# Layer-0 power attention: causal masking and fourth powers redistributed between the Vector and Pool engines, with the Tensor-engine job order adjusted

A Trainium2 kernel in raw Bass, reviewed for correctness before it was run.

## The reference

~~~python
import numpy as np
import jax
import jax.numpy as jnp
def _softmax(x, axis=-1):
    return jax.nn.softmax(x, axis=axis)
def _gelu(x):
    return jax.nn.gelu(x, approximate=True)
def _silu(x):
    return jax.nn.silu(x)
def _sigmoid(x):
    return jax.nn.sigmoid(x)
def _layernorm(x, axis=-1, eps=1e-05):
    m = jnp.mean(x, axis=axis, keepdims=True)
    v = jnp.var(x, axis=axis, keepdims=True)
    return (x - m) / jnp.sqrt(v + eps)
def _scatter_add(tgt, idx, src, axis=0):
    return tgt.at[idx].add(src)
def _segment_sum(src, seg, n):
    return jax.ops.segment_sum(src, seg, n)
kernel_name = 'mk_seq_postln_d2_jaxref_r8_158de6'
def setup_inputs(seed: int=0):
    np.random.seed(seed)
    _w = jnp.asarray
    def _L0_attn_setup():
        import jax, jax.numpy as jnp
        import numpy as np
        N_HEAD = 16
        POWER = 4
        key = jax.random.key(seed)
        k0, k1, k2 = jax.random.split(key, 3)
        B, T, C = (2, 256, 128)
        x = jax.random.normal(k0, (B, T, C), dtype=jnp.float32)
        W_attn = jax.random.normal(k1, (C, 3 * C), dtype=jnp.float32) * 0.02
        b_attn = jnp.zeros((3 * C,), dtype=jnp.float32)
        W_proj = jax.random.normal(k2, (C, C), dtype=jnp.float32) * 0.02
        b_proj = jnp.zeros((C,), dtype=jnp.float32)
        score_gain = jnp.asarray(4.0, dtype=jnp.float32)
        return {'x': x, 'W_attn': W_attn, 'b_attn': b_attn, 'W_proj': W_proj, 'b_proj': b_proj, 'score_gain': score_gain}
    _L0_attn_in = _L0_attn_setup()
    def _L0_ffn_setup():
        import jax, jax.numpy as jnp
        import numpy as np
        E = 16
        F_C = 2.0
        D = 128
        I = 4 * D
        IS = 2 * D
        B, S = (4, 128)
        key = jax.random.key(seed)
        ks = jax.random.split(key, 8)
        w = 0.02
        return {'hidden_states': jax.random.normal(ks[0], (B, S, D), dtype=jnp.float32), 'gate_w': jax.random.normal(ks[1], (E, D), dtype=jnp.float32) * w, 'Wg': jax.random.normal(ks[2], (E, I, D), dtype=jnp.float32) * w, 'Wu': jax.random.normal(ks[3], (E, I, D), dtype=jnp.float32) * w, 'Wd': jax.random.normal(ks[4], (E, D, I), dtype=jnp.float32) * w, 'Sg': jax.random.normal(ks[5], (IS, D), dtype=jnp.float32) * w, 'Su': jax.random.normal(ks[6], (IS, D), dtype=jnp.float32) * w, 'Sd': jax.random.normal(ks[7], (D, IS), dtype=jnp.float32) * w}
    _L0_ffn_in = _L0_ffn_setup()
    def _L1_attn_setup():
        import math
        import jax, jax.numpy as jnp
        import numpy as np
        D_MODEL = 128
        N_HEADS = 16
        D_K = D_MODEL // N_HEADS
        D_C = 32
        B, S = (2, 256)
        key = jax.random.key(seed)
        ks = jax.random.split(key, 7)
        sd = lambda fan_in: 1.0 / math.sqrt(fan_in)
        return {'x': jax.random.normal(ks[0], (B, S, D_MODEL), dtype=jnp.float32), 'W_dq': jax.random.uniform(ks[1], (D_MODEL, D_C), minval=-sd(D_MODEL), maxval=sd(D_MODEL), dtype=jnp.float32), 'W_uq': jax.random.uniform(ks[2], (D_C, N_HEADS * D_K), minval=-sd(D_C), maxval=sd(D_C), dtype=jnp.float32), 'W_dkv': jax.random.uniform(ks[3], (D_MODEL, D_C), minval=-sd(D_MODEL), maxval=sd(D_MODEL), dtype=jnp.float32), 'W_uk': jax.random.uniform(ks[4], (D_C, N_HEADS * D_K), minval=-sd(D_C), maxval=sd(D_C), dtype=jnp.float32), 'W_uv': jax.random.uniform(ks[5], (D_C, N_HEADS * D_K), minval=-sd(D_C), maxval=sd(D_C), dtype=jnp.float32), 'W_o': jax.random.uniform(ks[6], (N_HEADS * D_K, D_MODEL), minval=-sd(N_HEADS * D_K), maxval=sd(N_HEADS * D_K), dtype=jnp.float32)}
    _L1_attn_in = _L1_attn_setup()
    def _L1_ffn_setup():
        import jax, jax.numpy as jnp
        import numpy as np
        B, S, D, F, E, K = (4, 256, 128, 256, 8, 2)
        key = jax.random.key(seed)
        k0, k1, k2, k3, k4 = jax.random.split(key, 5)
        sD = 1.0 / np.sqrt(D).astype(np.float32)
        sF = 1.0 / np.sqrt(F).astype(np.float32)
        return {'hidden_states': jax.random.normal(k0, (B, S, D), jnp.float32), 'Wg': jax.random.normal(k1, (D, E), jnp.float32) * sD, 'W1': jax.random.normal(k2, (E, D, F), jnp.float32) * sD, 'W3': jax.random.normal(k3, (E, D, F), jnp.float32) * sD, 'W2': jax.random.normal(k4, (E, F, D), jnp.float32) * sF}
    _L1_ffn_in = _L1_ffn_setup()
    _d = {'L0_attn_x': _L0_attn_in['x'], 'L0_attn_W_attn': _L0_attn_in['W_attn'], 'L0_attn_b_attn': _L0_attn_in['b_attn'], 'L0_attn_W_proj': _L0_attn_in['W_proj'], 'L0_attn_b_proj': _L0_attn_in['b_proj'], 'L0_attn_score_gain': _L0_attn_in['score_gain'], 'L0_ffn_gate_w': _L0_ffn_in['gate_w'], 'L0_ffn_Wg': _L0_ffn_in['Wg'], 'L0_ffn_Wu': _L0_ffn_in['Wu'], 'L0_ffn_Wd': _L0_ffn_in['Wd'], 'L0_ffn_Sg': _L0_ffn_in['Sg'], 'L0_ffn_Su': _L0_ffn_in['Su'], 'L0_ffn_Sd': _L0_ffn_in['Sd'], 'L1_attn_W_dq': _L1_attn_in['W_dq'], 'L1_attn_W_uq': _L1_attn_in['W_uq'], 'L1_attn_W_dkv': _L1_attn_in['W_dkv'], 'L1_attn_W_uk': _L1_attn_in['W_uk'], 'L1_attn_W_uv': _L1_attn_in['W_uv'], 'L1_attn_W_o': _L1_attn_in['W_o'], 'L1_ffn_Wg': _L1_ffn_in['Wg'], 'L1_ffn_W1': _L1_ffn_in['W1'], 'L1_ffn_W3': _L1_ffn_in['W3'], 'L1_ffn_W2': _L1_ffn_in['W2']}
    _x0 = _d['L0_attn_x']
    _d['L0_attn_x'] = jax.random.normal(jax.random.fold_in(jax.random.key(seed), 1), (2, 1024, 128), dtype=_x0.dtype)
    del _x0
    return _d
def reference(L0_attn_x, L0_attn_W_attn, L0_attn_b_attn, L0_attn_W_proj, L0_attn_b_proj, L0_attn_score_gain, L0_ffn_gate_w, L0_ffn_Wg, L0_ffn_Wu, L0_ffn_Wd, L0_ffn_Sg, L0_ffn_Su, L0_ffn_Sd, L1_attn_W_dq, L1_attn_W_uq, L1_attn_W_dkv, L1_attn_W_uk, L1_attn_W_uv, L1_attn_W_o, L1_ffn_Wg, L1_ffn_W1, L1_ffn_W3, L1_ffn_W2):
    def _L0_attn_ref(x, W_attn, b_attn, W_proj, b_proj, score_gain):
        import jax, jax.numpy as jnp
        import numpy as np
        N_HEAD = 16
        POWER = 4
        B, T, C = x.shape
        H = N_HEAD
        D = C // H
        qkv = x @ W_attn + b_attn
        q, k, v = jnp.split(qkv, 3, axis=-1)
        to_heads = lambda t: t.reshape(B, T, H, D).transpose(0, 2, 1, 3)
        q, k, v = (to_heads(q), to_heads(k), to_heads(v))
        s = jnp.einsum('bhtd,bhsd->bhts', q, k)
        s = s - s.mean(axis=-1, keepdims=True)
        mad = jnp.abs(s).mean(axis=-1, keepdims=True) + 1e-06
        s = s / mad * score_gain
        causal = jnp.tril(jnp.ones((T, T), dtype=bool))
        s = jnp.where(causal[None, None], s, jnp.asarray(-1000.0, s.dtype))
        r = jnp.maximum(s, 0.0) ** POWER
        att = r / (r.sum(axis=-1, keepdims=True) + 1e-06)
        y = jnp.einsum('bhts,bhsd->bhtd', att, v)
        y = y.transpose(0, 2, 1, 3).reshape(B, T, C)
        return y @ W_proj + b_proj
    def _L0_ffn_ref(hidden_states, gate_w, Wg, Wu, Wd, Sg, Su, Sd):
        import jax, jax.numpy as jnp
        import numpy as np
        E = 16
        F_C = 2.0
        D = 128
        I = 4 * D
        IS = 2 * D
        B, S = (4, 128)
        b, s, d = hidden_states.shape
        T = b * s
        C = int(T * F_C / E)
        flat_x = hidden_states.reshape(T, d)
        logits = flat_x @ gate_w.T
        scores = jax.nn.softmax(logits, axis=-1).T
        topk_weight, topk_idx = jax.lax.top_k(scores, C)
        xg = flat_x[topk_idx]
        g = jnp.einsum('ecd,eid->eci', xg, Wg)
        u = jnp.einsum('ecd,eid->eci', xg, Wu)
        h = jax.nn.gelu(g, approximate=False) * u
        eo = jnp.einsum('eci,edi->ecd', h, Wd)
        eo = eo * topk_weight[..., None]
        flat_out = jnp.zeros_like(flat_x).at[topk_idx.reshape(-1)].add(eo.reshape(-1, d))
        out = flat_out.reshape(b, s, d)
        sg = hidden_states @ Sg.T
        su = hidden_states @ Su.T
        shared = jax.nn.gelu(sg, approximate=False) * su @ Sd.T
        return out + shared
    def _L1_attn_ref(x, W_dq, W_uq, W_dkv, W_uk, W_uv, W_o):
        import math
        import jax, jax.numpy as jnp
        import numpy as np
        D_MODEL = 128
        N_HEADS = 16
        D_K = D_MODEL // N_HEADS
        D_C = 32
        B, S = (2, 256)
        Bx, Sx, _ = x.shape
        c_q = x @ W_dq
        Q = (c_q @ W_uq).reshape(Bx, Sx, N_HEADS, D_K)
        c_kv = x @ W_dkv
        K = (c_kv @ W_uk).reshape(Bx, Sx, N_HEADS, D_K)
        V = (c_kv @ W_uv).reshape(Bx, Sx, N_HEADS, D_K)
        scores = jnp.einsum('bqhd,bkhd->bhqk', Q, K) / math.sqrt(D_K)
        causal = jnp.tril(jnp.ones((Sx, Sx), dtype=bool))
        scores = jnp.where(causal, scores, -jnp.inf)
        attn = jax.nn.softmax(scores, axis=-1)
        out = jnp.einsum('bhqk,bkhd->bqhd', attn, V).reshape(Bx, Sx, N_HEADS * D_K)
        return out @ W_o
    def _L1_ffn_ref(hidden_states, Wg, W1, W3, W2):
        import jax, jax.numpy as jnp
        import numpy as np
        B, S, D, F, E, K = (4, 256, 128, 256, 8, 2)
        b, s, d = hidden_states.shape
        e = Wg.shape[1]
        x = hidden_states.reshape(-1, d)
        t = x.shape[0]
        gates = jax.nn.softmax(x @ Wg, axis=-1)
        top_g, top_i = jax.lax.top_k(gates, K)
        top_g = top_g / top_g.sum(axis=-1, keepdims=True)
        w = jnp.zeros((t, e), x.dtype).at[jnp.arange(t)[:, None], top_i].add(top_g)
        gate_h = jax.nn.silu(jnp.einsum('td,edf->etf', x, W1))
        up = jnp.einsum('td,edf->etf', x, W3)
        y = jnp.einsum('etf,efd->etd', gate_h * up, W2)
        out = jnp.einsum('te,etd->td', w, y)
        return out.reshape(b, s, d)
    x = L0_attn_x
    x = _layernorm(x + _L0_attn_ref(x, L0_attn_W_attn, L0_attn_b_attn, L0_attn_W_proj, L0_attn_b_proj, L0_attn_score_gain), axis=-1)
    x = _layernorm(x + _L0_ffn_ref(x, L0_ffn_gate_w, L0_ffn_Wg, L0_ffn_Wu, L0_ffn_Wd, L0_ffn_Sg, L0_ffn_Su, L0_ffn_Sd), axis=-1)
    x = _layernorm(x + _L1_attn_ref(x, L1_attn_W_dq, L1_attn_W_uq, L1_attn_W_dkv, L1_attn_W_uk, L1_attn_W_uv, L1_attn_W_o), axis=-1)
    x = _layernorm(x + _L1_ffn_ref(x, L1_ffn_Wg, L1_ffn_W1, L1_ffn_W3, L1_ffn_W2), axis=-1)
    return x
_drawn_inputs = setup_inputs
def setup_inputs(seed=0):
    import zlib
    import numpy as np
    out = dict(_drawn_inputs(seed))
    spreads = {'L0_attn_b_attn': (0.0, 0.1), 'L0_attn_b_proj': (0.0, 0.1)}
    factors = {'L0_ffn_gate_w': 5.746,
     'L0_ffn_Wg': 7.765,
     'L0_ffn_Wu': 4.384,
     'L0_ffn_Wd': 4.185,
     'L1_attn_W_dq': 3.147,
     'L1_attn_W_uq': 3.197,
     'L1_attn_W_uk': 3.568}
    for name, (base, spread) in spreads.items():
        noise = np.random.default_rng([zlib.crc32(name.encode()), seed]).standard_normal(out[name].shape)
        drawn = base * np.exp(spread * noise) if base else spread * noise
        out[name] = jnp.asarray(drawn.astype(out[name].dtype))
    for name, factor in factors.items():
        out[name] = (out[name] * factor).astype(out[name].dtype)
    return out
~~~

## The kernel before

This version passed the check below.

Parts that the change does not touch are left out, as marked.

~~~python
from contextlib import ExitStack
import concourse.bass as bass
from concourse import mybir
F32 = mybir.dt.float32
BF16 = mybir.dt.bfloat16
F16 = mybir.dt.float16
I32 = mybir.dt.int32
U32 = mybir.dt.uint32
ALU = mybir.AluOpType
ACT = mybir.ActivationFunctionType
AX = mybir.AxisListType
P = 128
B = 2
T = 1024
NT = B * T // P
KT = T // P
H = 16
D = P // H
HQ = 4
NQ = B * H // HQ
BANK = 512
REP = 3
ROWS = REP * REP * D
VW = 32
EPS_LN = 1e-5
STEPS = [(0,)] + [(kt, KT - kt) for kt in range(1, KT // 2)] + [(KT // 2,)]
NS = len(STEPS)
def pieces(s):
    out, at = [], 0
    for kt in STEPS[s]:
        out.append((kt, at, T - kt * P))
        at += T - kt * P
    return out, at
def cut(lo, hi, edges):
    out, at = [], lo
    while at < hi:
        nxt = min(hi, ((at - edges) // BANK + 1) * BANK + edges)
        out.append((at, nxt))
        at = nxt
    return out
def score_cuts(s):
    return [(kt, a, b, kt * P + a - at) for kt, at, n in pieces(s)[0] for a, b in cut(at, at + n, 0)]
def value_cuts(s):
    return [(kt, at + qa - kt * P, qa, qb) for kt, at, n in pieces(s)[0] for qa, qb in cut(kt * P, T, 0)]
def spread(main, extra):
    out, done = [], 0
    for n, item in enumerate(main):
        out.append(item)
        upto = len(extra) * (n + 1) // len(main)
        out += extra[done:upto]
        done = upto
    return out + extra[done:]
TAIL = [(i, hh) for i in range(KT - 1) for hh in range(HQ)]
TAIL_AT = [len(TAIL) * s // NS for s in range(NS + 1)]
def step_jobs(s):
    return spread([("c", hh) for hh in range(HQ)], [("u", n) for n in range(TAIL_AT[s], TAIL_AT[s + 1])])
E0 = 16
I0 = 4 * P
CAP = 2 * B * T // E0
NH = CAP // P
IS = 2 * P
EB = P // E0
XW = P + E0
E1 = 8
TOP = 2
F1 = 2 * P
DC = 32
MROWS = ROWS + REP
NEG = -1e30
CH = B * T // BANK
CT = BANK // P
SCORE_BITS = 30
MAX_JOBS = [((0, CT * 2, 2), [(0, 0, P), (4, BANK, P)]), ((1, CT * 2, 2), [(1, 0, 2 * P), (5, BANK, 2 * P)]),
# ... lines 74 to 76 left out
MAX = [(hh, n) for hh in range(HQ) for n in range(len(MAX_JOBS))]
MAX_AT = [len(MAX) * s // NS for s in range(NS + 1)]
def build(nc, a, out):
    with ExitStack() as whole:
        def sem(name):
            return whole.enter_context(nc.semaphore(name))
        def dram(name, shape, dt):
            return nc.dram_tensor(name, shape, dt, kind="Internal").ap()
        def sb(name, shape, dt, scope=whole):
            return scope.enter_context(nc.sbuf_tensor(name, shape, dt))
# ... lines 87 to 94 left out
        causal_ps = [whole.enter_context(nc.psum_tensor(f"causal_ps{i}", [P, T], F32)) for i in range(2)]
        tail_ps = whole.enter_context(nc.psum_tensor("tail_ps", [P, T], F32))
        acc_ps = whole.enter_context(nc.psum_tensor("acc_ps", [P, T], F32))
        banks = [t[:, h * BANK:(h + 1) * BANK] for t in (causal_ps[0], causal_ps[1], tail_ps, acc_ps)
                 for h in range(2)]
        X = sb("X", [P, NT, P], F32)
        XT = sb("XT", [P, NT * P], F32)
        Y = sb("Y", [P, B, KT, P], F32)
        ident = sb("ident", [P, P], F32)
        Z = sb("Z", [P, NT, P], F32)
# ... lines 105 to 109 left out
        YT = sb("YT", [P, 2, BANK], F32)
        A = ExitStack()
# ... lines 112 to 120 left out
        QS = sb("QS", [P, 2, HQ, T], BF16, A)
        KS = sb("KS", [P, 2, HQ, T], BF16, A)
        VS = sb("VS", [P, 2, KT, HQ * VW], F32, A)
# ... lines 124 to 168 left out
        M = ExitStack()
# ... lines 170 to 175 left out
        S = sb("S", [P, NT, E0], F32, M)
# ... lines 177 to 179 left out
        SC = sb("SC", [P, 2, P], F32, M)
# ... lines 181 to 216 left out
        G = sb("G", [P, 4, NH, XW], F32, M)
        w_tok = sb("w_tok", [P, 4, NH], F32, M)
        GT = sb("GT", [P, 2, CAP], F32, M)
# ... lines 220 to 226 left out
        N = ExitStack()
# ... lines 228 to 230 left out
        QM = sb("QM", [P, 2, HQ, T], BF16, N)
        KM = sb("KM", [P, 2, HQ, T], BF16, N)
        QE = sb("QE", [P, 2, HQ, T], BF16, N)
        KE = sb("KE", [P, 2, HQ, T], BF16, N)
        VE = sb("VE", [P, 2, KT, HQ * VW], F32, N)
        EX = sb("EX", [P, 2, HQ, T], F32, N)
# ... lines 237 to 250 left out
        F = ExitStack()
        gate1 = sb("gate1", [P, E1], F32, F)
        GG = sb("GG", [P, NT, E1], F32, F)
# ... lines 254 to 258 left out
        GW = sb("GW", [P, NT, E1], F32, F)
        WT = sb("WT", [P, E1, NT], F32, F)
# ... lines 261 to 360 left out
        def _(sp):
            sp.dma_start(w_attn[:, :], a["w_attn"]).then_inc(w_in, 16)
            sp.dma_start(XT[:, 0:T], a["xT"][:, 0:T]).then_inc(xT_in[0], 16)
            sp.dma_start(b_cols[:, :], a["b_cols"]).then_inc(w_in, 16)
            sp.dma_start(b_v[:, :], a["b_attn"][2 * P:3 * P].unsqueeze(0).broadcast_to([P, P])).then_inc(w_in, 16)
            sp.dma_start(w_proj[:, :], a["w_proj"]).then_inc(w_in, 16)
            sp.dma_start(YT[:, 0, 0:P], a["b_proj"].unsqueeze(0).broadcast_to([P, P])).then_inc(w_in, 16)
            sp.dma_start(gain[:, :], a["gain"].broadcast_to([P, 1])).then_inc(w_in, 16)
            sp.dma_start(XT[:, T:2 * T], a["xT"][:, T:2 * T]).then_inc(xT_in[1], 16)
            sp.dma_start(X[:, :, :], a["x"].rearrange("(i p) c -> p i c", p=P)).then_inc(x_in, 16)
            for m in range(2 * B):
                b = m // 2
                for n in range(REP):
                    sp.wait_ge(part_done, REP * m + n + 1)
                    dst = k_rows[b * P:(b + 1) * P, :, n, :] if m % 2 else q_rows[b * P:(b + 1) * P, n, :, :]
                    sp.dma_start(dst, pt[n][:, :].unsqueeze(1).broadcast_to([P, REP, T])).then_inc(part_out[n], 16)
                if m % 2:
                    sp.wait_ge(v_sb, b + 1)
# ... lines 379 to 431 left out
            for m in range(2 * B):
                b = m // 2
                for n in range(REP):
                    sp.wait_ge(partE, REP * m + n + 1)
                    dst = k_rows[b * P:(b + 1) * P, :, n, :] if m % 2 else q_rows[b * P:(b + 1) * P, n, :, :]
                    sp.dma_start(dst, ptE[n][:, :].unsqueeze(1).broadcast_to([P, REP, T])).then_inc(partE_out[n], 16)
                if m % 2:
                    sp.wait_ge(vE_sb, b + 1)
# ... lines 440 to 500 left out
        def _(pe):
# ... lines 502 to 520 left out
            def causal(g, par, s, hh):
                at_least(pe, relu_done, HQ * NS * g + HQ * s + hh - 1)
                for kt, c0, c1, q0 in score_cuts(s):
                    mm = pe.matmul(causal_ps[hh % 2][:, c0:c1], KS[0:ROWS, par, hh, kt * P:(kt + 1) * P],
                                   QS[0:ROWS, par, hh, q0:q0 + c1 - c0], start=True, stop=True)
                mm.then_inc(causal_full, 1)
            def tail(g, par, n):
# ... lines 528 to 535 left out
                mm.then_inc(tail_full, 1)
            def sums(g, par, s, powered):
                rp, cuts = (par + s) % 2, value_cuts(s)
                def group(k):
                    kt, c0, qa, qb = cuts[k]
                    if k == 0 and powered:
                        pe.wait_ge(fourth_pool, NS * g + s + 1)
                        pe.wait_ge(fourth_dve, NS * g + s + 1)
                    if k == 0 and not powered:
                        pe.wait_ge(relu_done, HQ * NS * g + HQ * (s + 1))
                        if s == 0:
                            at_least(pe, acc_out, g)
                    for hh in range(HQ):
                        src, w = (R4, VS[:, par, kt, hh * VW:(hh + 1) * VW]) if powered else (R1, sum_sel[:, :])
                        last = powered and kt == STEPS[-2 if qb <= BANK else -1][0]
                        mm = pe.matmul(acc_ps[hh * VW:(hh + 1) * VW, qa:qb], w,
                                       src[:, rp, hh, c0:c0 + qb - qa],
                                       start=(kt == 0 and not powered), stop=last, tile_position=(0, hh * VW))
                    if k == len(cuts) - 1:
                        mm.then_inc(step_summed if powered else relu_summed, 1)
                return [lambda k=k: group(k) for k in range(len(cuts))]
            def turn(g):
                pe.wait_ge(acc_out, g + 1)
                for i in range(KT):
                    mm = pe.transpose(tail_ps[:, i * P:(i + 1) * P], Ysb[:, i * P:(i + 1) * P], ident[:, :])
                mm.then_inc(turned, 1)
            def quad(g, k, par, first=False):
                pe.wait_ge(stack_in[par], 16 * 3 * (k + 1))
                for s in range(NS):
                    if s == 3 and not first:
                        pe.wait_ge(tail_done, len(TAIL) * g + TAIL_AT[3])
                        turn(g - 1)
                    back = []
                    if s != 1 and not (first and s == 0):
                        back += sums(g, par, s - 1, False) if s else sums(g - 1, 1 - par, NS - 1, False)
                    if not (first and s < 2):
                        back += sums(g, par, s - 2, True) if s >= 2 else sums(g - 1, 1 - par, NS - 2 + s, True)
                    jobs = [(lambda kind=kind, n=n: causal(g, par, s, n) if kind == "c" else tail(g, par, n))
                            for kind, n in step_jobs(s)]
                    if s == 1:
                        for job in spread(jobs, back) + sums(g, par, 0, False):
                            job()
                    else:
                        for job in spread(jobs, back):
                            job()
            quad(0, 0, 0, first=True)
            with pe.Fori(0, NQ // 2 - 1) as j:
                quad(2 * j + 1, j, 1)
                quad(2 * j + 2, j + 1, 0)
            quad(NQ - 1, NQ // 2 - 1, 1)
            for job in (sums(NQ - 1, 1, NS - 1, False) + sums(NQ - 1, 1, NS - 2, True)
                        + sums(NQ - 1, 1, NS - 1, True)):
                job()
            pe.wait_ge(tail_done, len(TAIL) * NQ)
            turn(NQ - 1)
            def project(layer):
                pe.wait_ge(e_normed if layer else normed, NQ)
                for n in range(CH + 1):
                    if n < CH:
                        at_least(pe, yt_sb, CH * layer + n - 1)
                        for i in range(CT):
                            t = n * CT + i
                            mm = pe.transpose(banks[n % 2][:, i * P:(i + 1) * P],
                                              Y[:, t // KT, t % KT, :],
                                              ident[:, :])
                        mm.then_inc(yt_full, 1)
                    if n:
                        pe.wait_ge(yt_sb, CH * layer + n)
                        at_least(pe, z_sb, CH * layer + n - 2 if n > 2 else 0)
                        for i in range(CT):
                            mm = pe.matmul(banks[2 + (n - 1) % 2][:, i * P:(i + 1) * P],
# ... lines 607 to 789 left out
            def turn_exp(g):
# ... lines 791 to 793 left out
                mm.then_inc(e_turned, 1)
            def run_all(jobs):
                for job in jobs:
                    job()
# ... lines 798 to 802 left out
            for g in range(2):
# ... lines 804 to 807 left out
                turn_max(g)
            def exp_quad(g, k, par, with_max, first=False):
                pe.wait_ge(exp_in[par], 16 * 4 * (k + 1))
                if with_max:
# ... lines 812 to 821 left out
                if not first:
                    pe.wait_ge(m_sb, g + 3 if with_max else NQ)
                    at_least(pe, e_normed, g - 1)
                    turn_exp(g - 1)
            exp_quad(0, 0, 0, True, first=True)
            exp_quad(1, 0, 1, True)
            with pe.Fori(1, NQ // 2 - 1) as j:
                exp_quad(2 * j, j, 0, True)
                exp_quad(2 * j + 1, j, 1, True)
            exp_quad(NQ - 2, NQ // 2 - 1, 0, False)
            exp_quad(NQ - 1, NQ // 2 - 1, 1, False)
            run_all(exp_sums(NQ - 1, 1, NS - 1))
            pe.wait_ge(e_normed, NQ - 1)
# ... lines 835 to 844 left out
            KF = F1 // P
            def ffn_up(e, k, n, first):
                for m in range(KF):
                    c = CH * KF * e + KF * n + m
                    ring = (KF * n + m) % 2
                    if not (first and n == 0):
                        pe.wait_ge(f_hid, c - 1)
                    for w, o in ((w1, 0), (w3, 1)):
# ... lines 853 to 855 left out
            def ffn_down(e, k, n, first):
                pe.wait_ge(f_hid, CH * KF * e + KF * (n + 1))
                if not (first and n < 2):
                    pe.wait_ge(f_acc, CH * e + n - 1)
                for i in range(CT):
# ... lines 861 to 864 left out
            def ffn_two(e, kk, first):
                for k in range(2):
                    pe.wait_ge(f_win[k], 16 * 3 * (kk + 1))
                    first_k = first and k == 0
                    ffn_up(e + k, k, 0, first_k)
                    for n in range(CH):
                        if n + 1 < CH:
                            ffn_up(e + k, k, n + 1, False)
                        ffn_down(e + k, k, n, first_k)
            ffn_two(0, 0, True)
            with pe.Fori(1, E1 // 2) as j:
                ffn_two(2 * j, j, False)
        @block.scalar
        def _(act):
            for m in range(2 * B):
                for n in range(REP):
                    act.wait_ge(rest_done, REP * m + n + 1)
                    if m > 0:
                        act.wait_ge(part_out[n], 16 * m)
                    act.activation(pt[n][:, :], proj[:, m, :], ACT.Copy).then_inc(part_done, 1)
            def causal(g, par, s, hh):
                rp, width = (par + s) % 2, pieces(s)[1]
                act.wait_ge(causal_full, HQ * NS * g + HQ * s + hh + 1)
                if hh == 0:
                    at_least(act, relu_summed, NS * g + s - 1)
                    at_least(act, square_done, NS * g + s - 1)
                act.activation(R1[:, rp, hh, 0:width], causal_ps[hh % 2][:, 0:width], ACT.Relu).then_inc(relu_done, 1)
            def tail(g, par, n):
                i, hh = TAIL[n]
                if n == 0:
                    at_least(act, normed, g - 1)
                act.wait_ge(tail_full, len(TAIL) * g + n + 1)
                if n > 0 or not isinstance(g, int) or g > 0:
                    act.wait_ge(tail_done, len(TAIL) * g + n)
                act.activation(junk[:, 0:T - (i + 1) * P], tail_ps[:, 0:T - (i + 1) * P], ACT.Relu,
                               accum_out=tails[:, par, i, hh:hh + 1]).then_inc(tail_done, 1)
            def evacuate(g):
                act.wait_ge(step_summed, NS * (g + 1))
                at_least(act, turned, g)
                act.activation(Ysb[:, :], acc_ps[:, :], ACT.Copy).then_inc(acc_out, 1)
            def quad(g, par, first=False):
                for s in range(NS):
                    for kind, n in step_jobs(s):
                        if kind == "c":
                            causal(g, par, s, n)
                        else:
                            tail(g, par, n)
                    if s == 1 and not first:
                        evacuate(g - 1)
            for n in range(REP):
# ... lines 915 to 921 left out
            def project(layer):
                for n in range(CH):
                    act.wait_ge(yt_full, CH * layer + n + 1)
                    at_least(act, out_full, CH * layer + n - 1 if n > 1 else 0)
                    act.activation(YT[:, n % 2, :], banks[n % 2], ACT.Copy).then_inc(yt_sb, 1)
            def deviation(layer):
# ... lines 928 to 944 left out
            def gelu_expert(j, k):
                for m in range(I0 // P):
                    act.wait_ge(up_full, 16 * j + 4 * k + m + 1)
                    if k > 0 or not isinstance(j, int) or j > 0:
                        act.wait_ge(hid_done, 16 * j + 4 * k + m - 3)
                    act.activation(act_e[:, m, :], banks[2 + m][:, 0:CAP], ACT.Gelu).then_inc(gelu_done, 1)
# ... lines 951 to 973 left out
            def exp_evacuate(g):
                act.wait_ge(exp_summed, NS * (g + 1))
                at_least(act, e_turned, g)
                act.activation(Esb[:, :], acc_ps[:, :], ACT.Copy).then_inc(e_out, 1)
            def exp_quad(g, par, first=False):
                for s in range(NS):
                    for hh in range(HQ):
# ... lines 981 to 998 left out
            KF = F1 // P
            def silus(e, first):
                for c in range(CH * KF):
                    act.wait_ge(f_up, CH * KF * e + c + 1)
                    if not (first and c < 2):
                        act.wait_ge(f_hid, CH * KF * e + c - 1)
                    act.activation(act_f[:, c % 2, :], banks[2 * (c % 2)], ACT.Silu).then_inc(f_act, 1)
            silus(0, True)
            with act.Fori(1, E1) as e:
                silus(e, False)
            deviation(3)
        @block.vector
        def _(dve):
            chained = [0]
            def link(ins):
                ins.then_inc(dve_chain, 1)
                chained[0] += 1
                dve.wait_ge(dve_chain, chained[0])
# ... lines 1017 to 1030 left out
            for m in range(2 * B):
                f = proj[:, m, :]
                dve.wait_ge(proj_full, m + 1)
                if m % 2 == 0:
# ... lines 1035 to 1037 left out
                    dve.tensor_scalar(f, f, 1.0, None, ALU.mult).then_inc(rest_done, 1)
                else:
                    dve.tensor_scalar(f, causal_ps[1][:, :], b_cols[:, 1:2], 0.0, ALU.add, ALU.add,
                                      accum_out=gain_tmp[:, :]).then_inc(proj_sb, 1)
                    dve.wait_ge(proj_sb, m + 1)
                    link(dve.tensor_scalar(nrm[:, 0, 0:1], gain_tmp[:, :], -1.0 / T, None, ALU.mult))
                    dve.tensor_scalar(f, f, nrm[:, 0, 0:1], None, ALU.add).then_inc(rest_done, 1)
                for n in range(REP - 1):
                    dve.wait_ge(part_done, REP * m + n + 1)
                    dve.tensor_tensor(f, f, pt[n][:, :], ALU.subtract).then_inc(rest_done, 1)
                if m % 2:
                    b = m // 2
                    dve.wait_ge(v_full, b + 1)
                    at_least(dve, v_out, 16 * (NQ // B) * b)
                    for i in range(KT):
                        ins = dve.tensor_tensor(vx[:, i, :, 0:D],
                                                tail_ps[:, i * P:(i + 1) * P].rearrange("p (h d) -> p h d", d=D),
                                                b_v[:, :].rearrange("p (h d) -> p h d", d=D), ALU.add)
                    ins.then_inc(v_sb, 1)
            dve.wait_ge(v_out, 16 * NQ)
            dve.wait_ge(v_sb, B)
            def square(g, par, s):
                rp, width = (par + s) % 2, pieces(s)[1]
                at_least(dve, step_summed, NS * g + s - 1)
                for h0 in (0, 2):
                    dve.wait_ge(relu_done, HQ * NS * g + HQ * s + h0 + 2)
                    ins = dve.tensor_tensor(R4[:, rp, h0:h0 + 2, 0:width], R1[:, rp, h0:h0 + 2, 0:width],
                                            R1[:, rp, h0:h0 + 2, 0:width], ALU.mult)
                ins.then_inc(square_done, 1)
            def fourth(g, par, s):
                rp, width = (par + s) % 2, pieces(s)[1]
                dve.wait_ge(mask_done, NS * g + s + 1)
                dve.tensor_tensor(R4[:, rp, HQ - 1, 0:width], R4[:, rp, HQ - 1, 0:width],
                                  R4[:, rp, HQ - 1, 0:width], ALU.mult).then_inc(fourth_dve, 1)
            def y_of(k, par):
                heads = slice(HQ * D * k, HQ * D * (k + 1)) if isinstance(k, int) else bass.ds(k * (HQ * D), HQ * D)
                return Y[:, par, :, heads].rearrange("p i (h d) -> p i h d", d=D)
            def before(k, par):
                return (k, 0) if par else (k - 1, 1)
            def normalise(k, par):
                got = tail_ps[:, :].rearrange("p (i h w) -> p i h w", i=KT, w=VW)
                g = 2 * k + par
                sums, z, z2, z4, den, w = [nrm[:, n, :].rearrange("p (i h) -> p i h", h=HQ) for n in range(6)]
                dve.wait_ge(turned, g + 1)
                def then(ins):
                    ins.then_inc(dve_chain, 1)
                    step[0] += 1
                    dve.wait_ge(dve_chain, base + per * g + step[0])
                base, per, step = chained[0], 7, [0]
                then(dve.tensor_tensor(sums, got[:, :, :, D + 1], tails[:, par, :, :], ALU.add))
                then(dve.tensor_scalar(z, sums, 2.0 / T, 1e-6, ALU.mult, ALU.add))
                then(dve.tensor_scalar(z, z, gain_inv[:, 0:1], None, ALU.mult))
                then(dve.tensor_tensor(z2, z, z, ALU.mult))
                then(dve.tensor_tensor(z4, z2, z2, ALU.mult))
                then(dve.scalar_tensor_tensor(den, z4, 1e-6, got[:, :, :, D], ALU.mult, ALU.add))
                then(dve.reciprocal(w, den))
                dve.tensor_tensor(y_of(k, par), got[:, :, :, 0:D],
                                  w.unsqueeze(3).broadcast_to([P, KT, HQ, D]), ALU.mult).then_inc(normed, 1)
            def quad(k, par, first=False):
                g = 2 * k + par
                for s in range(NS):
                    if s == 3 and not first:
                        normalise(*before(k, par))
                    square(g, par, s)
                    if s > 0:
                        fourth(g, par, s - 1)
                    elif not first:
                        fourth(g - 1, 1 - par, NS - 1)
            quad(0, 0, first=True)
            with dve.Fori(0, NQ // 2 - 1) as j:
                quad(j, 1)
                quad(j + 1, 0)
            quad(NQ // 2 - 1, 1)
            fourth(NQ - 1, 1, NS - 1)
            normalise(NQ // 2 - 1, 1)
            chained[0] += 7 * NQ
            def residual(layer):
                for n in range(CH):
                    dve.wait_ge(out_full, CH * layer + n + 1)
                    dve.tensor_tensor(Z[:, n * CT:(n + 1) * CT, :], X[:, n * CT:(n + 1) * CT, :],
                                      banks[2 + n % 2].rearrange("p (i d) -> p i d", d=P), ALU.add).then_inc(z_sb, 1)
            def layer_norm(layer):
                for i in range(NT):
                    dve.bn_stats(stats[:, i, :], Z[:, i, :]).then_inc(ln_stat, 1)
                for i in range(NT):
                    dve.wait_ge(ln_stat, NT * layer + i + 1)
                    ins = dve.bn_aggr(mean_var[:, i, :], stats[:, i, :])
                ins.then_inc(ln_var, 1)
                dve.wait_ge(ln_std, layer + 1)
                dve.reciprocal(spread_sb[:, 1, :], spread_sb[:, 0, :]).then_inc(ln_rec, 1)
                dve.wait_ge(ln_rec, layer + 1)
                dve.wait_ge(ln_var, layer + 1)
                for i in range(NT):
                    ins = dve.tensor_scalar(X[:, i, :], Z[:, i, :], mean_var[:, i, 0:1], spread_sb[:, 1, i:i + 1],
                                            ALU.subtract, ALU.mult)
                ins.then_inc(ln_x, 1)
            dve.wait_ge(res_in, 1)
            residual(0)
# ... lines 1136 to 1139 left out
            link(dve.tensor_reduce(row1[:, :], got, AX.X, ALU.max))
            dve.tensor_tensor(S[:, :, :], got, row1[:, :].unsqueeze(2).broadcast_to([P, NT, E0]),
                              ALU.subtract).then_inc(row_max, 1)
            dve.wait_ge(exps, 1)
            link(dve.tensor_reduce(row2[:, :], S[:, :, :], AX.X, ALU.add))
            link(dve.reciprocal(row3[:, :], row2[:, :]))
            dve.tensor_tensor(S[:, :, :], S[:, :, :], row3[:, :].unsqueeze(2).broadcast_to([P, NT, E0]),
                              ALU.mult).then_inc(probs, 1)
            for n in range(CH):
# ... lines 1149 to 1212 left out
            for q in range(2):
# ... lines 1214 to 1216 left out
                for h in range(NH):
                    ins = dve.tensor_tensor(turned_l[:, q, h, :, :], own_hi[:, :, :],
                                            lists[:, q, h * 8:(h + 1) * 8].unsqueeze(1).broadcast_to([P, 16, 8]),
                                            ALU.mult)
            ins.then_inc(list_sb, 1)
            dve.wait_ge(idx_full, 1)
            dve.tensor_copy(idx[:, :, :].rearrange("p (q e) h -> p q h e", q=2),
# ... lines 1224 to 1239 left out
            def weigh(j, k):
# ... lines 1241 to 1243 left out
                for h in range(NH):
                    ins = dve.tensor_scalar(out_e[:, k % 2, h, :], banks[6 + k % 2][:, h * P:(h + 1) * P],
                                            w_tok[:, k, h:h + 1], None, ALU.mult)
                ins.then_inc(out_sb, 1)
            def four_experts(j):
                take_tokens(j, 0)
# ... lines 1250 to 1291 left out
            def parts_of_max(g, par):
# ... lines 1293 to 1300 left out
                src = tail_ps[0:HQ * KT, 0:P]
                def then(n, ins):
                    ins.then_inc(m_chain, 1)
                    dve.wait_ge(m_chain, 4 * g + n)
                then(1, dve.tensor_copy(mparts[:, 0, :], src))
# ... lines 1306 to 1309 left out
            def exp_normalise(k, par):
# ... lines 1311 to 1316 left out
                dve.tensor_tensor(y_of(k, par), got[:, :, :, 0:D],
                                  d3.unsqueeze(3).broadcast_to([P, KT, HQ, D]), ALU.mult).then_inc(e_normed, 1)
            for g in range(2):
                for n in range(len(MAX)):
                    row_max_of(g, g, n)
                parts_of_max(g, g)
            def max_quad(k, par, first=False):
                g = 2 * k + par
                for n in range(len(MAX)):
# ... lines 1326 to 1346 left out
            link(dve.reciprocal(rowF[:, 2, :], rowF[:, 1, :]))
            link(dve.tensor_tensor(GG[:, :, :], GG[:, :, :], rowF[:, 2, :].unsqueeze(2).broadcast_to([P, NT, E1]), ALU.mult))
            dve.wait_ge(masks0, 6)
            for i0 in range(0, NT, 4):
                mine = GG[:, i0:i0 + 4, :].unsqueeze(3).broadcast_to([P, 4, E1, E1])
                other = GG[:, i0:i0 + 4, :].unsqueeze(2).broadcast_to([P, 4, E1, E1])
                dve.tensor_tensor(cmp_a[:, i0:i0 + 4, :, :], other, mine, ALU.is_gt)
                link(dve.tensor_tensor(cmp_b[:, i0:i0 + 4, :, :], other, mine, ALU.is_equal))
            low = lower[:, :, :].unsqueeze(1).broadcast_to([P, NT, E1, E1])
            link(dve.tensor_tensor(cmp_b[:, :, :, :], cmp_b[:, :, :, :], low, ALU.mult))
            link(dve.tensor_tensor(cmp_a[:, :, :, :], cmp_a[:, :, :, :], cmp_b[:, :, :, :], ALU.add))
# ... lines 1358 to 1361 left out
            link(dve.tensor_tensor(WT[:, :, :], GW[:, :, :].rearrange("p i e -> p e i"),
                                   rowF[:, 1, :].unsqueeze(1).broadcast_to([P, E1, NT]), ALU.mult))
            link(dve.tensor_copy(Z[:, :, :], X[:, :, :]))
            dve.nop().then_inc(f_max, 1)
            KF = F1 // P
            def hidden1(e, n, first):
                for m in range(KF):
                    c = KF * n + m
                    dve.wait_ge(f_act, CH * KF * e + c + 1)
                    if m == 0 and not (first and n < 2):
                        dve.wait_ge(f_y, CH * e + n - 1)
                    dve.tensor_tensor(hid_f[:, n % 2, m, :], act_f[:, c % 2, :], banks[2 * (c % 2) + 1],
                                      ALU.mult).then_inc(f_hid, 1)
            def add_up(e, n, first):
                dve.wait_ge(f_y, CH * e + n + 1)
                if not first:
                    dve.wait_ge(f_acc, CH * e + n - 3)
                for i in range(CT):
                    t = n * CT + i
                    w = WT[:, 0, t:t + 1] if isinstance(e, int) else WT[:, bass.ds(e, 1), t:t + 1].rearrange("p o t -> p (o t)")
                    ins = dve.scalar_tensor_tensor(Z[:, t, :], banks[4 + n % 2][:, i * P:(i + 1) * P], w, Z[:, t, :],
                                                   ALU.mult, ALU.add)
                ins.then_inc(f_acc, 1)
            def expert1(e, first):
                hidden1(e, 0, first)
                for n in range(CH):
                    if n + 1 < CH:
                        hidden1(e, n + 1, first)
                    add_up(e, n, first)
            expert1(0, True)
            with dve.Fori(1, E1) as e:
                expert1(e, False)
            dve.wait_ge(f_acc, CH * E1)
            layer_norm(3)
        @block.gpsimd
        def _(pool):
            pool.wait_ge(consts, 1)
            pool.affine_select(out=ident[:, :], in_=ident[:, :], compare_op=ALU.is_equal, fill=0.0, base=0,
                               pattern=[[-1, P]], channel_multiplier=1).then_inc(consts, 1)
            pool.memset(upto[:, :], 1.0).then_inc(upto_ready, 1)
            pool.wait_ge(upto_ready, 1)
            pool.affine_select(out=upto[:, :], in_=upto[:, :], compare_op=ALU.is_ge, fill=0.0, base=0,
                               pattern=[[1, P]], channel_multiplier=-1).then_inc(upto_ready, 1)
            pool.wait_ge(upto_ready, 2)
            def quad(g, par):
                for s in range(NS):
                    rp, width = (par + s) % 2, pieces(s)[1]
                    pool.wait_ge(square_done, NS * g + s + 1)
                    for kt, at, _ in pieces(s)[0]:
                        ins = pool.tensor_tensor(R4[:, rp, :, at:at + P], R4[:, rp, :, at:at + P],
                                                 upto[:, :].unsqueeze(1).broadcast_to([P, HQ, P]), ALU.mult)
                    ins.then_inc(mask_done, 1)
                    pool.wait_ge(mask_done, NS * g + s + 1)
                    pool.tensor_tensor(R4[:, rp, 0:HQ - 1, 0:width], R4[:, rp, 0:HQ - 1, 0:width],
                                       R4[:, rp, 0:HQ - 1, 0:width], ALU.mult).then_inc(fourth_pool, 1)
            pool.wait_ge(x_in, 16)
            pool.wait_ge(w_in, 16 * 6)
            pool.tensor_tensor(X[:, :, :], X[:, :, :], YT[:, 0, 0:P].unsqueeze(1).broadcast_to([P, NT, P]),
                               ALU.add).then_inc(res_in, 1)
            with pool.Fori(0, NQ // 2) as j:
                quad(2 * j, 0)
                quad(2 * j + 1, 1)
            pool.wait_ge(normed, NQ)
            def link(n, ins):
                ins.then_inc(pool_chain, 1)
                pool.wait_ge(pool_chain, n)
            pool.iota(iota_i[:, :], pattern=[[0, P // E0], [1, E0]], base=0, channel_multiplier=0)
            link(1, pool.memset(same_e[:, :], 0.0))
            for o in range(-(P // E0) + 1, P // E0):
                link(o + 8 + 1, pool.affine_select(out=same_e[:, :], in_=same_e[:, :], compare_op=ALU.not_equal, fill=1.0,
                                                   base=o * E0, pattern=[[-1, P]], channel_multiplier=1))
            link(17, pool.memset(own_e[:, :, :], 1.0))
            pool.affine_select(out=before_e[:, :], in_=same_e[:, :], compare_op=ALU.is_gt, fill=0.0, base=0,
                               pattern=[[1, P]], channel_multiplier=-1).then_inc(masks0, 1)
            link(18, pool.memset(rank_a[:, 0:P], 1.0))
            pool.affine_select(out=before_t[:, :], in_=rank_a[:, 0:P], compare_op=ALU.is_gt, fill=0.0, base=0,
# ... lines 1438 to 1455 left out
            def gather(e, k):
                src = idx[:, e, :] if isinstance(e, int) else idx[:, bass.ds(e, 1), :].rearrange("p o h -> p (o h)")
                pool.tensor_copy(idx_in[:, k, :], src).then_inc(idx_ready, 1)
                return 1
# ... lines 1460 to 1464 left out
            def scatter(j, k):
                e = 4 * j + k
                src = idx[:, e, :] if isinstance(e, int) else idx[:, bass.ds(e, 1), :].rearrange("p o h -> p (o h)")
                pool.tensor_copy(idx_out[:, k, :], src).then_inc(idx_ready, 1)
                pool.wait_ge(idx_ready, 4 + (8 * j if not isinstance(j, int) or j < 3 else 24) + scat_at(j, k))
                pool.wait_ge(out_sb, e + 1)
                if not (isinstance(e, int) and e == 0):
                    pool.wait_ge(scattered, 16 * NH * e)
                carry_waits()
# ... lines 1474 to 1477 left out
            ORDER = [("g", 0), ("g", 1), ("s", 0), ("g", 2), ("s", 1), ("g", 3), ("s", 2), ("s", 3)]
            def scat_at(j, k):
                order = ORDER if not isinstance(j, int) or j < 3 else [o for o in ORDER if o[0] == "s"]
                return order.index(("s", k)) + 1
            pool.wait_ge(idx_sb, 1)
# ... lines 1483 to 1513 left out
_INS = {
# ... lines 1515 to 1540 left out
def kernel(**inputs):
# ... lines 1542 to 1546 left out
    for name, (source, lay) in _INS.items():
        arr = _np.ascontiguousarray(lay(_np.asarray(inputs[source])))
        arrays[f"in_{name}"] = arr
        aps[name] = nc.dram_tensor(f"in_{name}", arr.shape, mybir.dt.from_np(arr.dtype), kind="ExternalInput").ap()
    out = nc.dram_tensor("out_x", (B * T, P), F32, kind="ExternalOutput").ap()
# ... lines 1552 to 1555 left out
~~~

## The change

The change balances the fourth-power stage of layer-0 attention across engines. The causal mask moves from Pool to the Vector engine and is applied to each pair of heads right after its square. `POOL_HEADS` then decides per step how many heads Pool raises to the fourth power, and the Vector engine takes the rest in the same step. The Tensor engine issues the fourth-power sums early in each step, after the first two jobs, so that the `R4` buffers come free sooner.

~~~diff
--- before.py
+++ after.py
@@ -24,8 +24,9 @@
 VW = 32
 EPS_LN = 1e-5
 STEPS = [(0,)] + [(kt, KT - kt) for kt in range(1, KT // 2)] + [(KT // 2,)]
 NS = len(STEPS)
+POOL_HEADS = [3, 2, 3, 2, 3]
 def pieces(s):
     out, at = [], 0
     for kt in STEPS[s]:
         out.append((kt, at, T - kt * P))
@@ -567,17 +568,18 @@
                         turn(g - 1)
                     back = []
                     if s != 1 and not (first and s == 0):
                         back += sums(g, par, s - 1, False) if s else sums(g - 1, 1 - par, NS - 1, False)
+                    fourths = []
                     if not (first and s < 2):
-                        back += sums(g, par, s - 2, True) if s >= 2 else sums(g - 1, 1 - par, NS - 2 + s, True)
+                        fourths = sums(g, par, s - 2, True) if s >= 2 else sums(g - 1, 1 - par, NS - 2 + s, True)
                     jobs = [(lambda kind=kind, n=n: causal(g, par, s, n) if kind == "c" else tail(g, par, n))
                             for kind, n in step_jobs(s)]
                     if s == 1:
-                        for job in spread(jobs, back) + sums(g, par, 0, False):
+                        for job in jobs[:2] + fourths + jobs[2:] + sums(g, par, 0, False):
                             job()
                     else:
-                        for job in spread(jobs, back):
+                        for job in jobs[:2] + fourths + spread(jobs[2:], back):
                             job()
             quad(0, 0, 0, first=True)
             with pe.Fori(0, NQ // 2 - 1) as j:
                 quad(2 * j + 1, j, 1)
@@ -886,9 +888,9 @@
                 rp, width = (par + s) % 2, pieces(s)[1]
                 act.wait_ge(causal_full, HQ * NS * g + HQ * s + hh + 1)
                 if hh == 0:
                     at_least(act, relu_summed, NS * g + s - 1)
-                    at_least(act, square_done, NS * g + s - 1)
+                    at_least(act, square_done, 2 * (NS * g + s - 1))
                 act.activation(R1[:, rp, hh, 0:width], causal_ps[hh % 2][:, 0:width], ACT.Relu).then_inc(relu_done, 1)
             def tail(g, par, n):
                 i, hh = TAIL[n]
                 if n == 0:
@@ -1060,16 +1062,20 @@
                 rp, width = (par + s) % 2, pieces(s)[1]
                 at_least(dve, step_summed, NS * g + s - 1)
                 for h0 in (0, 2):
                     dve.wait_ge(relu_done, HQ * NS * g + HQ * s + h0 + 2)
-                    ins = dve.tensor_tensor(R4[:, rp, h0:h0 + 2, 0:width], R1[:, rp, h0:h0 + 2, 0:width],
-                                            R1[:, rp, h0:h0 + 2, 0:width], ALU.mult)
-                ins.then_inc(square_done, 1)
+                    dve.tensor_tensor(R4[:, rp, h0:h0 + 2, 0:width], R1[:, rp, h0:h0 + 2, 0:width],
+                                      R1[:, rp, h0:h0 + 2, 0:width], ALU.mult).then_inc(square_done, 1)
+                    dve.wait_ge(square_done, 2 * NS * g + 2 * s + h0 // 2 + 1)
+                    for kt, at, _ in pieces(s)[0]:
+                        ins = dve.tensor_tensor(R4[:, rp, h0:h0 + 2, at:at + P], R4[:, rp, h0:h0 + 2, at:at + P],
+                                                upto[:, :].unsqueeze(1).broadcast_to([P, 2, P]), ALU.mult)
+                    ins.then_inc(mask_done, 1)
             def fourth(g, par, s):
-                rp, width = (par + s) % 2, pieces(s)[1]
-                dve.wait_ge(mask_done, NS * g + s + 1)
-                dve.tensor_tensor(R4[:, rp, HQ - 1, 0:width], R4[:, rp, HQ - 1, 0:width],
-                                  R4[:, rp, HQ - 1, 0:width], ALU.mult).then_inc(fourth_dve, 1)
+                rp, width, h0 = (par + s) % 2, pieces(s)[1], POOL_HEADS[s]
+                dve.wait_ge(mask_done, 2 * NS * g + 2 * s + 2)
+                dve.tensor_tensor(R4[:, rp, h0:HQ, 0:width], R4[:, rp, h0:HQ, 0:width],
+                                  R4[:, rp, h0:HQ, 0:width], ALU.mult).then_inc(fourth_dve, 1)
             def y_of(k, par):
                 heads = slice(HQ * D * k, HQ * D * (k + 1)) if isinstance(k, int) else bass.ds(k * (HQ * D), HQ * D)
                 return Y[:, par, :, heads].rearrange("p i (h d) -> p i h d", d=D)
             def before(k, par):
@@ -1098,18 +1104,14 @@
                 for s in range(NS):
                     if s == 3 and not first:
                         normalise(*before(k, par))
                     square(g, par, s)
-                    if s > 0:
-                        fourth(g, par, s - 1)
-                    elif not first:
-                        fourth(g - 1, 1 - par, NS - 1)
+                    fourth(g, par, s)
             quad(0, 0, first=True)
             with dve.Fori(0, NQ // 2 - 1) as j:
                 quad(j, 1)
                 quad(j + 1, 0)
             quad(NQ // 2 - 1, 1)
-            fourth(NQ - 1, 1, NS - 1)
             normalise(NQ // 2 - 1, 1)
             chained[0] += 7 * NQ
             def residual(layer):
                 for n in range(CH):
@@ -1405,16 +1407,14 @@
             pool.wait_ge(upto_ready, 2)
             def quad(g, par):
                 for s in range(NS):
                     rp, width = (par + s) % 2, pieces(s)[1]
-                    pool.wait_ge(square_done, NS * g + s + 1)
-                    for kt, at, _ in pieces(s)[0]:
-                        ins = pool.tensor_tensor(R4[:, rp, :, at:at + P], R4[:, rp, :, at:at + P],
-                                                 upto[:, :].unsqueeze(1).broadcast_to([P, HQ, P]), ALU.mult)
-                    ins.then_inc(mask_done, 1)
-                    pool.wait_ge(mask_done, NS * g + s + 1)
-                    pool.tensor_tensor(R4[:, rp, 0:HQ - 1, 0:width], R4[:, rp, 0:HQ - 1, 0:width],
-                                       R4[:, rp, 0:HQ - 1, 0:width], ALU.mult).then_inc(fourth_pool, 1)
+                    for h0, h1 in ((0, 2), (2, POOL_HEADS[s])):
+                        if h0 < h1:
+                            pool.wait_ge(mask_done, 2 * NS * g + 2 * s + h0 // 2 + 1)
+                            ins = pool.tensor_tensor(R4[:, rp, h0:h1, 0:width], R4[:, rp, h0:h1, 0:width],
+                                                     R4[:, rp, h0:h1, 0:width], ALU.mult)
+                    ins.then_inc(fourth_pool, 1)
             pool.wait_ge(x_in, 16)
             pool.wait_ge(w_in, 16 * 6)
             pool.tensor_tensor(X[:, :, :], X[:, :, :], YT[:, 0, 0:P].unsqueeze(1).broadcast_to([P, NT, P]),
                                ALU.add).then_inc(res_in, 1)
~~~

## The check

The check is the build for the chip, then a run in the instruction-level simulator with its race detector on. The run must end, and the outputs must be finite and agree with the reference within bounds. The ways it can end:

A. it passes
B. a data race: two accesses to the same memory (SBUF, PSUM or DRAM) that nothing orders, a PSUM bank conflict among them
C. a semaphore race: a wait that different increments can meet, or an increment or clear that is not ordered with a wait and can change what the wait sees
D. deadlock or hang: instructions wait on each other for ever, whether the build finds the cycle, the simulator stops, or the run times out
E. NaN or inf turns up in an output or on the way
F. wrong values: finite, but they differ from the reference by more than the check allows
G. a read of memory that was never written or still holds another tile's data, or an access out of bounds
H. the build refuses the kernel: no space, an operand or instruction that the hardware rules do not allow, or a check of the builder such as low-precision accumulation
I. the chip stops the program with an error

## The review, before the run

**`upto`, least trusted.** Pool writes it with `pool.memset(upto[:, :], 1.0)` and then an `affine_select` that brings `upto_ready` to 2. Before the change only Pool's attention loop read the finished `upto`, behind `pool.wait_ge(upto_ready, 2)`. The Vector engine was ordered after it through `mask_done`.

Now `square` on the Vector engine reads `upto[:, :].unsqueeze(1).broadcast_to([P, 2, P])`. Its waits are `step_summed` (PE), `relu_done` (ACT) and `square_done` (itself). None of them descends from Pool's write at g=0, s=0:
- `relu_done` comes from `causal_full`, then from `stack_in`, whose chain starts at the projections.
- PE probably waits on `consts` for `ident`, but Pool raises `consts` before it touches `upto`.
- `res_in` would cover `upto`, but the Vector engine waits on it only after all attention.
- `fourth_pool` comes after the first mask.

The change adds no `dve.wait_ge(upto_ready, 2)`. Only left-out code, such as the Vector prologue or PE's opening lines, could hold such an edge, and the old Vector code had no early need of it. The Trainium skill (architecture overview) says that engines are independent and ordered only by semaphores. The values would be right in time by many microseconds, but a detector that works on ordering would still report Pool's write against the Vector read.

**`R4`, safe.**
- Each half is squared, and the engine waits for `square_done` at `2 * NS * g + 2 * s + h0 // 2 + 1`. It then masks the diagonal blocks and raises `mask_done`.
- Per step `mask_done` grows by 2. Pool waits for +1 (heads 0:2) and +2 (heads 2:3); the Vector `fourth` waits for +2.
- `POOL_HEADS = [3, 2, 3, 2, 3]` has NS=5 entries. Pool owns 0:3 or 0:2 and Vector owns 3:4 or 2:4, with no overlap and no gap. When it is 2, the second Pool pass is skipped and `ins` is the first instruction, so `fourth_pool` still rises once per step.
- PE waits for both fourth counters at `NS * g + s + 1`. Reuse two steps later waits for `step_summed`.
- rp = (par+s)%2 keeps alternating across quads, since NS is odd and par follows g.
- One increment on the last of several in-order instructions is a form the old kernel already used.

**`R1`, safe.** ACT's wait `2 * (NS * g + s - 1)` equals both halves through step s-2. `relu_summed` is unchanged.

**Semaphores, safe.** All increments of `square_done` and `mask_done` come from the Vector engine in order, reaching 2·5·8 = 80. `fourth_dve` reaches 40: the call for the last step moved inside the quad, and the extra tail call is removed.

**Deadlock, none found.**
- PE at step s issues c0 and u0, then waits for the fourths of s-2. Those need relus and squares of s-2, whose PE work was issued earlier, and `step_summed` through s-4.
- Vector `square(s)` needs the sums of s-2, which PE issues in step s without needing `square(s)`.
- At s=3, `normalise` follows `fourth(2)`, which needs only earlier work, so `normed` can advance.
- At s=1, the last powered sums precede `sums(g, par, 0, False)`, so `evacuate(g - 1)` can meet its count before PE waits on `acc_out`.

**PSUM accumulation, safe.**
- At s=0, powered step 3 now precedes relu step 4. Bank 0 closes at kt=3 with powered step 3, and step 4 starts at query 512, so it touches only bank 1.
- Bank 1 still closes with powered step 4, after relu step 4.
- The starting relu sums of step 0 still come after the previous quad's last powered sums and after `acc_out`.

**Shapes and numerics, safe.** The mask still covers `at:at + P` of each piece, before the second squaring. All operands start at partition 0 and the arithmetic is the same. The extra register-valued waits are a small build risk.

Chances: A 0.32, B 0.57, C 0.02, D 0.03, E 0.005, F 0.02, G 0.01, H 0.02, I 0.005.

Forecast: B

## The result

The version failed with a data race.

~~~text
RaceCondition: Single-core race (core 0)
READ(upto) without proper synchronization with prior op WRITE(upto) which is Pool instruction #8, but this READ is only synchronized with Pool instructions through #6.
Prior Instruction I-8629 :  PL TensorScalarAffineSelect wait:S[upto_ready]>=1 out=[dt.float32@upto_set:[[128, 128], [1, 128]]] in=[R[Pool_zero], dt.float32@upto_set:[[128, 128], [1, 128]]] base=0 pattern=[[1, 128]] channel_multiplier=-1 compare_op=AluOpType.is_ge fill_value=nan  update:S[upto_ready]++1
Current Instruction I-6398 : DVE TensorTensor wait:S[square_done]>=1 out=[dt.float32@R4_set:[[8192, 128], [1024, 2], [1, 128]]] in=[dt.float32@R4_set:[[8192, 128], [1024, 2], [1, 128]], dt.float32@upto_set:[[128, 128], [0, 2], [1, 128]]] op=AluOpType.mult  update:S[mask_done]++1
  Fil
~~~

## The repair

A later version passed the same check. Against the failing version:

~~~diff
--- before.py
+++ after.py
@@ -1052,18 +1052,19 @@
                     dve.wait_ge(v_full, b + 1)
                     at_least(dve, v_out, 16 * (NQ // B) * b)
                     for i in range(KT):
                         ins = dve.tensor_tensor(vx[:, i, :, 0:D],
                                                 tail_ps[:, i * P:(i + 1) * P].rearrange("p (h d) -> p h d", d=D),
                                                 b_v[:, :].rearrange("p (h d) -> p h d", d=D), ALU.add)
                     ins.then_inc(v_sb, 1)
             dve.wait_ge(v_out, 16 * NQ)
             dve.wait_ge(v_sb, B)
+            dve.wait_ge(upto_ready, 2)
             def square(g, par, s):
                 rp, width = (par + s) % 2, pieces(s)[1]
                 at_least(dve, step_summed, NS * g + s - 1)
                 for h0 in (0, 2):
                     dve.wait_ge(relu_done, HQ * NS * g + HQ * s + h0 + 2)
                     dve.tensor_tensor(R4[:, rp, h0:h0 + 2, 0:width], R1[:, rp, h0:h0 + 2, 0:width],
                                       R1[:, rp, h0:h0 + 2, 0:width], ALU.mult).then_inc(square_done, 1)
                     dve.wait_ge(square_done, 2 * NS * g + 2 * s + h0 // 2 + 1)
                     for kt, at, _ in pieces(s)[0]:
@@ -1398,19 +1399,18 @@
         @block.gpsimd
         def _(pool):
             pool.wait_ge(consts, 1)
             pool.affine_select(out=ident[:, :], in_=ident[:, :], compare_op=ALU.is_equal, fill=0.0, base=0,
                                pattern=[[-1, P]], channel_multiplier=1).then_inc(consts, 1)
             pool.memset(upto[:, :], 1.0).then_inc(upto_ready, 1)
             pool.wait_ge(upto_ready, 1)
             pool.affine_select(out=upto[:, :], in_=upto[:, :], compare_op=ALU.is_ge, fill=0.0, base=0,
                                pattern=[[1, P]], channel_multiplier=-1).then_inc(upto_ready, 1)
-            pool.wait_ge(upto_ready, 2)
             def quad(g, par):
                 for s in range(NS):
                     rp, width = (par + s) % 2, pieces(s)[1]
                     for h0, h1 in ((0, 2), (2, POOL_HEADS[s])):
                         if h0 < h1:
                             pool.wait_ge(mask_done, 2 * NS * g + 2 * s + h0 // 2 + 1)
                             ins = pool.tensor_tensor(R4[:, rp, h0:h1, 0:width], R4[:, rp, h0:h1, 0:width],
                                                      R4[:, rp, h0:h1, 0:width], ALU.mult)
                     ins.then_inc(fourth_pool, 1)
~~~

## Which parts matter

Each of these was run through the same check:

- only the part of the repair at lines 1061 to 1061 (from `def square(g, par, s):`) of the failing version: passed the check
- only the part of the repair at lines 1407 to 1407 (from `pool.wait_ge(upto_ready, 2)`) of the failing version: failed with a data race, as before

## Why

**The fault.** The change moves the causal mask from Pool to the Vector engine. The new Vector instruction in `square` takes `upto[:, :].unsqueeze(1).broadcast_to([P, 2, P])` as its second input. Pool still writes `upto` in two steps. `pool.memset(upto[:, :], 1.0)` brings `upto_ready` to 1, and the `affine_select` with `compare_op=ALU.is_ge` brings it to 2.

In the old kernel the only readers of the finished `upto` shown were on Pool, behind `pool.wait_ge(upto_ready, 2)`. In the attention code shown the Vector engine did not touch it. Its `fourth` read the masked result, after `dve.wait_ge(mask_done, NS * g + s + 1)`. The change moves the reader to another engine and leaves the wait behind on Pool.

**How the message comes about.**
- The tool's current instruction is a Vector `TensorTensor` with `wait:S[square_done]>=1`. The wait in the code is `2 * NS * g + 2 * s + h0 // 2 + 1`, which equals 1 only for g=0, s=0, h0=0. `STEPS[0]` is `(0,)`, so that half has one mask multiplication. This is the first mask of the kernel.
- The prior instruction is Pool's `affine_select`, with `wait:S[upto_ready]>=1` and `update:S[upto_ready]++1`.
- Ahead of that read, `square` names `step_summed` (with a count of -1 at g=0, s=0), `relu_done` and `square_done`. These are raised by PE, ACT and the Vector engine, and at these first counts none follows from the `affine_select`.
- The tool agrees: the write is "Pool instruction #8", and the read is synchronized "only ... through #6". Some earlier Pool work does reach the Vector engine, but not the last write of `upto`.
- `dve.wait_ge(res_in, 1)` would order it, but it stands after all of attention.

**The repair.** `dve.wait_ge(upto_ready, 2)` is added on the Vector engine just before `def square`, so it runs once, ahead of every mask. Pool raises `upto_ready` twice in the code shown, the second time on the `affine_select` itself. A value of 2 therefore means that the finished mask is in place. One wait is enough, because no line shown writes `upto` again and the Vector queue is in order.

This orders the write and the read, so it cures the race and does not merely silence the check. The part run at line 1061 holds this wait alone, and it passed.

The other part removes `pool.wait_ge(upto_ready, 2)` from Pool. Alone it failed with the same race, so it has nothing to do with the cure. It is a tidy-up: Pool's attention loop no longer reads `upto`.

The remaining changes include `POOL_HEADS`, the doubled `square_done` and `mask_done` counts, the `fourth` call moved into its own step and the new PE job order. They passed unaltered once the wait was in place.

**Not settled.** The tool does not name the edge that carries the ordering through Pool #6. The wait on `consts` for `ident` is a plausible source, but the PE lines that would show it are left out. The tool also prints `fill_value=nan` where the code says `fill=0.0`. Nothing shown explains this, and the repair does not touch it. No run shows whether the read would ever return wrong data.

## On a chip

The Trainium skill's architecture overview says that engines run in parallel and that unsynchronised access to the same memory is a real hazard, so by rule the fault exists on a chip as well. If the Vector engine read `upto` early, it would take values that are unset or still all 1.0, and the causal mask would be wrong. By the code, Pool writes the mask near its start and the first read follows projections and several DMAs, so harm looks unlikely in practice; this was not run on a chip.

## The review in hindsight

The review was right and named the exact pair: Pool's write of `upto` and the Vector read at g=0, s=0. The deciding step was to list every wait ahead of the new read and ask which engine raises it: "None of them descends from Pool's write at g=0, s=0". It then separated early Pool progress from the write that mattered: "Pool raises `consts` before it touches `upto`". The tool's "only synchronized with Pool instructions through #6" fits that distinction.

It kept A at 0.32 because an edge might have stood in left-out lines, which was a fair reserve. It also named the missing line, `dve.wait_ge(upto_ready, 2)`, which is the wait that the part run at line 1061 shows to be sufficient. The areas it called safe (`R4`, `R1`, the counts and the PSUM order) passed the check unaltered in that run.

## What to carry to other kernels

When an operation moves from one engine to another, list all of its inputs, constants and masks included, and check that the new engine waits for the writer of each. A wait left in the old engine's stream orders nothing for the new one unless the new one in turn waits, directly or through other engines, on something that the old engine raises after it. Follow each semaphore back to the instruction that raises it: an edge from an earlier instruction of the same engine does not cover a later write. Check also whether the constant is written again later: here one wait before the first read passed, and no line shown writes `upto` a second time after it is finished.
